# A change to a kernel

A Trainium2 kernel in raw Bass. Each change is traced through the code before it is run; then its result is given, and at the end why.

## The inputs

The reference program's inputs, by name, type and shape:

~~~text
dense_ctx: float32 [1024, 16]
ids: int32 [1024, 24]
tbl_0: float32 [1000, 16]
tbl_1: float32 [125000, 16]
tbl_2: float32 [125000, 16]
tbl_3: float32 [1250, 16]
tbl_4: float32 [1000, 16]
tbl_5: float32 [12500, 16]
tbl_6: float32 [1250, 16]
tbl_7: float32 [12500, 16]
tbl_8: float32 [1000, 16]
tbl_9: float32 [1250, 16]
tbl_10: float32 [1000, 16]
tbl_11: float32 [1250, 16]
tbl_12: float32 [12500, 16]
tbl_13: float32 [1250, 16]
tbl_14: float32 [1000, 16]
tbl_15: float32 [1250, 16]
tbl_16: float32 [1250, 16]
tbl_17: float32 [12500, 16]
tbl_18: float32 [1000, 16]
tbl_19: float32 [125000, 16]
tbl_20: float32 [125000, 16]
tbl_21: float32 [125000, 16]
tbl_22: float32 [1250, 16]
tbl_23: float32 [125000, 16]
W_top1: float32 [208, 512]
b_top1: float32 [512]
W_top2: float32 [512, 256]
b_top2: float32 [256]
W_top3: float32 [256, 1]
L0_rec_W0: float32 [576, 64]
L0_rec_W1: float32 [1536, 64]
L0_rec_W2: float32 [1536, 64]
~~~

## The kernel

This version passes the check below.

~~~python
from contextlib import ExitStack
import numpy as np
import concourse.bass as bass
from concourse import mybir
F32 = mybir.dt.float32
BF16 = mybir.dt.bfloat16
I32 = mybir.dt.int32
ALU = mybir.AluOpType
ACT = mybir.ActivationFunctionType
AX_X = mybir.AxisListType.X
P = 128
B, F, D = 1024, 24, 16
H = 64
TILES = B // P
COLS = D * P
BLK = 512
HALF = 2 * BLK
PARTS = 3
FP = PARTS * F
N1 = 512
N2 = 256
JS = F // 2 + 1
J_CHUNK = P // F
L1_CHUNKS = -(-JS // J_CHUNK)
L1_ROWS = [F * min(J_CHUNK, JS - J_CHUNK * c) for c in range(L1_CHUNKS)]
COMMON_ROWS = J_CHUNK * F
L2_CHUNKS = F // 2
SEL_L2 = 0
SEL_L1 = SEL_L2 + L2_CHUNKS * P
SEL_COMMON = SEL_L1 + L1_CHUNKS * COMMON_ROWS
SEL_FIELDS = SEL_COMMON + COMMON_ROWS
SEL_COLS = SEL_FIELDS + F
L2_ITEMS = [("L2", c, h) for c in range(L2_CHUNKS) for h in range(2)]
L1_ITEMS = [[("L1", c, h) for c in range(L1_CHUNKS)] for h in range(2)]
L2_BEFORE, L2_BETWEEN = 14, 4
FULL = (L2_ITEMS[:L2_BEFORE] + L1_ITEMS[0] + L2_ITEMS[L2_BEFORE:L2_BEFORE + L2_BETWEEN] + L1_ITEMS[1]
        + L2_ITEMS[L2_BEFORE + L2_BETWEEN:])
PER_STEP = len(FULL)
FIRST_ITEMS = L1_ITEMS[0] + L1_ITEMS[1]
PRO = len(FIRST_ITEMS)
LAG = 3
PAIR_BUFS = 6
COMMON_AT = (11, 12)
DMA_CHUNKS = [1, 3, 5, 7, 9, 11]
DMA_BUFS = 3
def by_dma(what):
    return what[0] == "L2" and what[1] in DMA_CHUNKS
def spread_list(items, commons):
    uses = []
    for n, what in enumerate(items):
        uses += [("common", h) for h in range(2) if commons and n == COMMON_AT[h]]
        if not by_dma(what):
            uses.append(("item", n))
    return uses
SPREADS = spread_list(FULL, True)
SPREADS_LAST = spread_list(L2_ITEMS, False)
SPLIT_AT = 5
SIDE = {5: ("x2t", 0), 6: ("x2t", 1), 7: ("xt", 0), 8: ("xt", 1), 10: ("gram", 0), 12: ("gram", 1),
        13: ("gram", 2), 15: ("gram", 3), 17: ("x0t", 0)}
SIDE_FIRST = {n: s for n, s in SIDE.items() if s[0] in ("xt", "x0t")}
SIDE_LAST = {n: s for n, s in SIDE.items() if s[0] != "xt"}
GK = 4
GROUPS = P // 8
NC = L2_CHUNKS + 1
def build_tower(nc, ids, tables, w0a, w0b, w1, w2, wt1a, wt1b, bt1, wt2, bt2, wt3, dense_t, sel_in,
                mask_in, ident_in, out):
    with ExitStack() as ctx:
        def sb(name, shape, dt=F32):
            return ctx.enter_context(nc.sbuf_tensor(name, shape, dt))
        def sem(name):
            return ctx.enter_context(nc.semaphore(name))
        sel = sb("sel", [FP, SEL_COLS], BF16)
        mask = sb("mask", [P, 8])
        ident = sb("ident", [P, P])
        ident_b = sb("ident_b", [P, P], BF16)
        w0_a = sb("w0_a", [COMMON_ROWS, L1_CHUNKS, H])
        w0_b = sb("w0_b", [COMMON_ROWS, L1_CHUNKS, H])
        w0 = sb("w0", [COMMON_ROWS, L1_CHUNKS, H])
        w1_sb = sb("w1_sb", [P, L2_CHUNKS, H])
        w2_sb = sb("w2_sb", [P, L2_CHUNKS, H])
        wt1a_sb = sb("wt1a_sb", [P, N1])
        wt1b_sb = sb("wt1b_sb", [H + D, N1])
        wt2_sb = sb("wt2_sb", [P, N1 // P, N2])
        wt3_sb = sb("wt3_sb", [P, N2 // P])
        bt1_sb = sb("bt1_sb", [P, N1 // P])
        bt2_sb = sb("bt2_sb", [P, N2 // P])
        ids_sb = sb("ids_sb", [P, TILES, F], I32)
        emb = [sb(f"emb{s}", [P, F * D]) for s in range(2)]
        rest = sb("rest", [P, F * D])
        parts = sb("parts", [P, D, FP], BF16)
        x0parts = [sb(f"x0parts{s}", [FP, COLS], BF16) for s in range(2)]
        common = sb("common", [COMMON_ROWS, COLS])
        x1 = [sb(f"x1_{s}", [P, COLS]) for s in range(2)]
        spread_in = [sb(f"spread_in{s}", [P, COLS]) for s in range(DMA_BUFS)]
        pairs = [sb(f"pairs{s}", [P, HALF]) for s in range(PAIR_BUFS)]
        x2 = sb("x2", [H, COLS])
        x2t = sb("x2t", [P, GROUPS, H])
        x0diag = sb("x0diag", [P, GROUPS, 2, 8, NC])
        gram = sb("gram", [P, NC, B])
        z1 = sb("z1", [P, 2 * TILES, BLK // D])
        zin_b = sb("zin_b", [H + D, B])
        h2 = sb("h2", [P, N2 // P, B])
        y = sb("y", [1, B])
        def h1(m):
            return x1[m // 2][:, (m % 2) * B:(m % 2 + 1) * B]
        x0_dram = [nc.dram_tensor(f"x0_dram{s}", (F, COLS), F32).ap() for s in range(2)]
        spread = [ctx.enter_context(nc.psum_tensor(f"spread{s}", [P, HALF], F32)) for s in range(2)]
        acc2 = ctx.enter_context(nc.psum_tensor("acc2", [P, 2, BLK], F32))
        acc1 = ctx.enter_context(nc.psum_tensor("acc1", [P, BLK], F32))
        misc = ctx.enter_context(nc.psum_tensor("misc", [P, BLK], F32))
        misc_b = misc[0:FP, :].bitcast(BF16)
        const_in = sem("const_in")
        mlp_in = sem("mlp_in")
        ids_in = sem("ids_in")
        const_done = sem("const_done")
        gathered = [sem(f"gathered{s}") for s in range(2)]
        split_step = sem("split_step")
        misc_ready = sem("misc_ready")
        misc_free = sem("misc_free")
        spread_ready = sem("spread_ready")
        common_done = sem("common_done")
        x0_stored = [sem(f"x0_stored{s}") for s in range(2)]
        spread_landed = [sem(f"spread_landed{s}") for s in range(DMA_BUFS)]
        pairs_done = sem("pairs_done")
        main_done = sem("main_done")
        x1_done = sem("x1_done")
        z1_done = sem("z1_done")
        x2_done = sem("x2_done")
        z_ready = sem("z_ready")
        z_fold = sem("z_fold")
        z_copied = sem("z_copied")
        mlp_ready = sem("mlp_ready")
        mlp_done = sem("mlp_done")
        stored = sem("stored")
        def item(i, n):
            return PRO + PER_STEP * i + n
        def uses_of(i):
            return SPREADS if has_next(i) else SPREADS_LAST
        def spread_number(i, use):
            return (2 + PRO) + len(SPREADS) * i + uses_of(i).index(use)
        def spread_slot(i, use):
            return uses_of(i).index(use) % 2
        def rounds(i):
            return 2 if isinstance(i, int) and i == 0 else 2 + len(SIDE_FIRST) + len(SIDE) * (i - 1)
        def side_of(i):
            if isinstance(i, int) and i == 0:
                return SIDE_FIRST
            if isinstance(i, int) and i == TILES - 1:
                return SIDE_LAST
            return SIDE
        def items_of(i):
            return L2_ITEMS if isinstance(i, int) and i == TILES - 1 else FULL
        def has_next(i):
            return not (isinstance(i, int) and i == TILES - 1)
        def has_last(i):
            return not (isinstance(i, int) and i == 0)
        def after(eng, s, value):
            if not (isinstance(value, int) and value <= 0):
                eng.wait_ge(s, value)
        def cols(h, half):
            return slice((2 * h + half) * BLK, (2 * h + half + 1) * BLK)
        def group_cols(t, k):
            return t[:, k * P:(k + 1) * P]
        def steps(eng, body):
            body(0, 0)
            with eng.Fori(0, (TILES - 2) // 2) as turn:
                body(turn * 2 + 1, 1)
                body(turn * 2 + 2, 0)
            body(TILES - 1, 1)
        block = ctx.enter_context(nc.Block())
        @block.sync
        def _(sp):
            sp.dma_start(ids_sb[:, :, :], ids.rearrange("(t p) f -> p t f", p=P)).then_inc(ids_in, 16)
            for dst, src in ((sel, sel_in), (ident, ident_in), (mask, mask_in), (w0_a, w0a), (w0_b, w0b),
                             (w1_sb, w1), (w2_sb, w2)):
                sp.dma_start(dst[:], src).then_inc(const_in, 16)
            for dst, src in ((wt1a_sb[:, :], wt1a), (wt1b_sb[:, :], wt1b), (wt2_sb[:, :, :], wt2), (wt3_sb[:, :], wt3),
                             (bt1_sb[:, :], bt1), (bt2_sb[:, :], bt2), (zin_b[H:H + D, :], dense_t)):
                sp.dma_start(dst, src).then_inc(mlp_in, 16)
            def load_spread(j, i, slot):
                c, buf = DMA_CHUNKS[j], j % DMA_BUFS
                items = items_of(i)
                if j >= DMA_BUFS:
                    sp.wait_ge(pairs_done, item(i, items.index(("L2", DMA_CHUNKS[j - DMA_BUFS], 1))) + 1)
                elif has_last(i):
                    sp.wait_ge(pairs_done, item(i, FULL.index(("L2", DMA_CHUNKS[j - DMA_BUFS], 1)) - PER_STEP) + 1)
                if j == 0:
                    sp.wait_ge(x0_stored[slot], (i - slot) * 8 + 16)
                for e in range(2):
                    sp.dma_start(spread_in[buf][e * H:(e + 1) * H, :],
                                 x0_dram[slot][2 * c + e:2 * c + e + 1, :].to_broadcast([H, COLS]))\
                        .then_inc(spread_landed[buf], 16)
            def body(i, slot):
                for j in range(len(DMA_CHUNKS)):
                    load_spread(j, i, slot)
            steps(sp, body)
            sp.wait_ge(mlp_done, 8 + 4 + 2)
            sp.dma_start(out.rearrange("b o -> o b"), y[:, :]).then_inc(stored, 16)
            sp.wait_ge(stored, 16)
        @block.gpsimd
        def _(pool):
            pool.wait_ge(ids_in, 16)
            for t in range(TILES):
                if t >= 2:
                    pool.wait_ge(split_step, 4 * (t - 1))
                e3 = emb[t % 2][:, :].rearrange("p (f d) -> p f d", f=F)
                for f in range(F):
                    pool.indirect_dma_start(
                        out=e3[:, f, :], out_offset=None, in_=tables[f],
                        in_offset=bass.IndirectOffsetOnAxis(ap=ids_sb[:, t, f:f + 1], axis=0),
                    ).then_inc(gathered[t % 2], 16)
        @block.vector
        def _(dve):
            dve.wait_ge(const_in, 16 * 7)
            dve.tensor_copy(ident_b[:, :], ident[:, :]).then_inc(const_done, 1)
            dve.tensor_tensor(w0[:, :, :], w0_a[:, :, :], w0_b[:, :, :], ALU.add).then_inc(const_done, 1)
            for k in range(GROUPS):
                last = dve.tensor_copy(x0diag[:, k, :, :, L2_CHUNKS],
                                       mask[:, :].rearrange("p (a b) -> p a b", a=1).to_broadcast([P, 2, 8]))
            last.then_inc(const_done, 1)
            def split(t, slot, before):
                src = emb[slot][:, :].rearrange("p (f d) -> p d f", f=F)
                r = rest[:, :].rearrange("p (d f) -> p d f", f=F)
                dve.wait_ge(gathered[slot], (t - slot) * (8 * F) + 16 * F)
                after(dve, misc_ready, before)
                dve.tensor_copy(parts[:, :, 0:F], src).then_inc(split_step, 1)
                dve.wait_ge(split_step, 4 * t + 1)
                dve.tensor_tensor(r, src, parts[:, :, 0:F], ALU.subtract).then_inc(split_step, 1)
                dve.wait_ge(split_step, 4 * t + 2)
                dve.tensor_copy(parts[:, :, F:2 * F], r).then_inc(split_step, 1)
                dve.wait_ge(split_step, 4 * t + 3)
                dve.tensor_tensor(parts[:, :, 2 * F:3 * F], r, parts[:, :, F:2 * F], ALU.subtract)\
                    .then_inc(split_step, 1)
            def product(number, what, source, slot, buf):
                layer, c, h = what
                rows = P if layer == "L2" else L1_ROWS[c]
                other = x1[slot] if layer == "L2" else common
                after(dve, main_done, number - PAIR_BUFS + 1)
                dve.tensor_tensor(pairs[buf][0:rows, :], source[0:rows, :],
                                  other[0:rows, h * HALF:(h + 1) * HALF], ALU.mult).then_inc(pairs_done, 1)
            def sum_x1(tile, h):
                dve.tensor_reduce(z1[:, bass.ds(tile * 2 + h, 1), :].rearrange("p a (k r) -> p (a k) r", r=8),
                                  acc1[:, :].rearrange("p (k d r) -> p k r d", d=D, r=8),
                                  AX_X, ALU.add).then_inc(z1_done, 1)
            split(0, 0, 0)
            for n, what in enumerate(FIRST_ITEMS):
                dve.wait_ge(common_done, what[2] + 1)
                if n == 5:
                    dve.wait_ge(x1_done, 1)
                dve.wait_ge(spread_ready, 2 + n + 1)
                product(n, what, spread[n % 2], 0, n % PAIR_BUFS)
                if n == 5:
                    sum_x1(0, 0)
            z_at0 = [n for n, w in enumerate(FULL) if w[0] == "L1" and w[2] == 0][-1] + LAG + 3
            def body(i, slot):
                for n, what in enumerate(items_of(i)):
                    layer, c, h = what
                    if n == SPLIT_AT and has_next(i):
                        split(i + 1, 1 - slot, last_transposes(i))
                    if c == 0 and layer == "L2":
                        dve.wait_ge(x1_done, 2 * i + h + 1)
                    if c == 0 and layer == "L1":
                        dve.wait_ge(common_done, 2 * (i + 1) + h + 1)
                    if n == z_at0 and has_next(i):
                        dve.wait_ge(x1_done, 2 * (i + 1) + 1)
                    if by_dma(what):
                        j = DMA_CHUNKS.index(c)
                        source = spread_in[j % DMA_BUFS][:, h * HALF:(h + 1) * HALF]
                        landed = len(DMA_CHUNKS) // DMA_BUFS * i + j // DMA_BUFS + 1
                        dve.wait_ge(spread_landed[j % DMA_BUFS], 32 * landed)
                    else:
                        source = spread[spread_slot(i, ("item", n))]
                        dve.wait_ge(spread_ready, spread_number(i, ("item", n)) + 1)
                    product(item(i, n), what, source, slot, n % PAIR_BUFS)
                    if n == 1:
                        sum_x1(i, 1)
                    if n == z_at0 and has_next(i):
                        sum_x1(i + 1, 0)
            def last_transposes(i):
                if isinstance(i, int) and i == 0:
                    return 2
                order = [s for _, s in sorted(SIDE.items())]
                done = order.index(("xt", 1)) + 1
                if isinstance(i, int) and i == 1:
                    return 2 + 2
                return rounds(i) - len(SIDE) + done
            steps(dve, body)
        @block.scalar
        def _(act):
            def copy(dst, src):
                return act.activation(dst, src, ACT.Copy)
            def take(number, what, slot, i):
                kind, r = what
                act.wait_ge(misc_ready, number + 1)
                if kind == "xt":
                    copy(x0parts[1 - slot][:, :].rearrange("p (k d r) -> p d k r", d=D, r=8)[:, r * 8:(r + 1) * 8],
                         misc_b.rearrange("p (d k r) -> p d k r", d=8, r=8)).then_inc(misc_free, 1)
                elif kind == "x0t":
                    x0 = misc[:, 0:GROUPS * F].rearrange("p (k e c) -> p k e c", k=GROUPS, e=2)
                    for b in range(8):
                        last = act.activation(x0diag[:, :, :, b, 0:L2_CHUNKS], x0, ACT.Copy, scale=mask[:, b:b + 1])
                    last.then_inc(misc_free, 1)
                elif kind == "x2t":
                    copy(x2t[:, r * 8:(r + 1) * 8, :], misc[:, :].rearrange("p (k h) -> p k h", k=8))\
                        .then_inc(misc_free, 1)
                else:
                    at = (i - 1) * P + r * GK * 8
                    copy(gram[:, :, bass.ds(at, GK * 8)],
                         misc[:, 0:GK * 8 * NC].rearrange("p (b c) -> p c b", c=NC)).then_inc(misc_free, 1)
            def take_common(number, buf, h, tile, slot):
                if h == 0:
                    after(act, x0_stored[1 - slot], (tile - 1 + slot) * 8)
                act.wait_ge(spread_ready, number + 1)
                copy(common[:, h * HALF:(h + 1) * HALF], spread[buf][0:COMMON_ROWS, :]).then_inc(common_done, 1)
                if h == 1:
                    act.wait_ge(common_done, 2 * tile + 2)
                    act.dma_start(x0_dram[slot], common[0:F, :]).then_inc(x0_stored[slot], 16)
            def take_x1(last_item, h, slot):
                act.wait_ge(main_done, last_item + 1)
                for half in range(2):
                    for dup in range(2):
                        last = copy(x1[slot][dup * H:(dup + 1) * H, cols(h, half)], acc1[half * H:(half + 1) * H, :])
                last.then_inc(x1_done, 1)
            def take_x2(last_item, h):
                act.wait_ge(main_done, last_item + 1)
                for half in range(2):
                    last = copy(x2[:, cols(h, half)], acc2[half * H:(half + 1) * H, h, :])
                last.then_inc(x2_done, 1)
            act.wait_ge(const_in, 16 * 7)
            take(0, ("xt", 0), 1, 0)
            take(1, ("xt", 1), 1, 0)
            for h in range(2):
                take_common(h, h, h, 0, 0)
            for h in range(2):
                take_x1(3 * h + 2, h, 0)
            def last_l1(h):
                return [n for n, w in enumerate(FULL) if w[0] == "L1" and w[2] == h][-1]
            def body(i, slot):
                side = side_of(i)
                if has_last(i):
                    take_x2(item(i, -2), 0)
                    take_x2(item(i, -1), 1)
                at = {}
                rnd = 0
                for n in range(len(items_of(i)) + LAG):
                    if n in side:
                        take(rounds(i) + rnd, side[n], slot, i)
                        rnd += 1
                    if has_next(i):
                        for h in range(2):
                            if n == COMMON_AT[h]:
                                use = ("common", h)
                                take_common(spread_number(i, use), spread_slot(i, use), h, i + 1, 1 - slot)
                        for h in range(2):
                            if n == last_l1(h) + LAG:
                                take_x1(item(i, last_l1(h)), h, 1 - slot)
            steps(act, body)
            act.wait_ge(main_done, item(TILES - 1, len(L2_ITEMS)))
            for h in range(2):
                for half in range(2):
                    last = copy(x2[:, cols(h, half)], acc2[half * H:(half + 1) * H, h, :])
                last.then_inc(x2_done, 1)
            base = rounds(TILES - 1) + len(SIDE_LAST)
            for r, what in enumerate([("x2t", 0), ("x2t", 1)] + [("gram", r) for r in range(4)]):
                take(base + r, what, 0, TILES)
            act.wait_ge(z1_done, 2 * TILES)
            for half in range(2):
                copy(zin_b[0:H, :].rearrange("p (t e b) -> p e t b", e=2, b=BLK // D)[:, half],
                     z1[half * H:(half + 1) * H, :, :]).then_inc(z_copied, 1)
            act.wait_ge(z_fold, 1)
            for b in range(2):
                copy(gram[H:P, L2_CHUNKS, b * BLK:(b + 1) * BLK], acc1[b * H:(b + 1) * H, :]).then_inc(z_copied, 1)
            for n in range(8):
                m, b = n // 2, n % 2
                act.wait_ge(mlp_ready, n + 1)
                if n == 0:
                    act.wait_ge(mlp_in, 16 * 7)
                act.activation(h1(m)[:, b * BLK:(b + 1) * BLK], spread[n % 2][:, 0:BLK], ACT.Relu,
                               bias=bt1_sb[:, m:m + 1]).then_inc(mlp_done, 1)
            for n in range(4):
                m, b = n // 2, n % 2
                act.wait_ge(mlp_ready, 8 + n + 1)
                act.activation(h2[:, m, b * BLK:(b + 1) * BLK], spread[n % 2][:, 0:BLK], ACT.Relu,
                               bias=bt2_sb[:, m:m + 1]).then_inc(mlp_done, 1)
            for b in range(2):
                act.wait_ge(mlp_ready, 12 + b + 1)
                copy(y[:, b * BLK:(b + 1) * BLK], spread[b][0:1, 0:BLK]).then_inc(mlp_done, 1)
        @block.tensor
        def _(pe):
            def spread_x0(first, rows, src, h, ring):
                for half in range(2):
                    last = pe.matmul(spread[ring][0:rows, half * BLK:(half + 1) * BLK], sel[:, first:first + rows],
                                     src[:, cols(h, half)], start=True, stop=True)
                last.then_inc(spread_ready, 1)
            def spread_item(what, x0, x0_next, ring):
                layer, c, h = what
                if layer == "L2":
                    spread_x0(SEL_L2 + c * P, P, x0, h, ring)
                else:
                    spread_x0(SEL_L1 + c * COMMON_ROWS, L1_ROWS[c], x0_next, h, ring)
            def contract(number, what, tile, buf):
                layer, c, h = what
                if c == 0 and layer == "L2":
                    after(pe, x2_done, 2 * (tile - 1) + h + 1)
                if c == 0 and layer == "L1":
                    after(pe, z1_done, 2 * tile + h)
                pe.wait_ge(pairs_done, number + 1)
                chunks = L2_CHUNKS if layer == "L2" else L1_CHUNKS
                for half in range(2):
                    rows = P if layer == "L2" else L1_ROWS[c]
                    w = w1_sb[:, c, :] if layer == "L2" else w0[0:rows, c, :]
                    acc = acc2[half * H:(half + 1) * H, h, :] if layer == "L2" else acc1[half * H:(half + 1) * H, :]
                    last = pe.matmul(acc, w, pairs[buf][0:rows, half * BLK:(half + 1) * BLK],
                                     start=(c == 0), stop=(c == chunks - 1))
                last.then_inc(main_done, 1)
            def side_waits(number, what, i):
                after(pe, misc_free, number)
                if what[0] == "x2t":
                    pe.wait_ge(x2_done, 2 * i)
            def side_round(number, what, slot, i):
                kind, r = what
                if kind == "xt":
                    pe.wait_ge(split_step, 4 * (i + 1) + 4)
                    for d in range(8):
                        last = pe.transpose(misc_b[:, d * P:(d + 1) * P], parts[:, r * 8 + d, :], ident_b[:, :])
                elif kind == "x0t":
                    for k in range(GROUPS):
                        last = pe.matmul(misc[:, k * F:(k + 1) * F], group_cols(x0parts[slot][:, :], k),
                                         sel[:, SEL_FIELDS:SEL_FIELDS + F], start=True, stop=True)
                elif kind == "x2t":
                    for k in range(8):
                        last = pe.transpose(misc[:, k * H:(k + 1) * H], group_cols(x2[:, :], r * 8 + k),
                                            ident[0:H, 0:H])
                else:
                    for k in range(GK):
                        for e in range(2):
                            last = pe.matmul(misc[e * H:(e + 1) * H, k * 8 * NC:(k + 1) * 8 * NC],
                                             x2t[:, r * GK + k, :], x0diag[:, r * GK + k, e, :, :],
                                             start=True, stop=True)
                last.then_inc(misc_ready, 1)
            pe.wait_ge(const_done, 3)
            side_round(0, ("xt", 0), 1, -1)
            side_waits(1, ("xt", 1), -1)
            side_round(1, ("xt", 1), 1, -1)
            pe.wait_ge(misc_free, 2)
            for h in range(2):
                spread_x0(SEL_COMMON, COMMON_ROWS, x0parts[0], h, h)
            for n, what in enumerate(FIRST_ITEMS):
                if n < 2:
                    pe.wait_ge(common_done, n + 1)
                else:
                    pe.wait_ge(pairs_done, n - 1)
                spread_item(what, None, x0parts[0], n % 2)
                if n >= 2:
                    contract(n - 2, FIRST_ITEMS[n - 2], 0, (n - 2) % PAIR_BUFS)
            for n in range(PRO - 2, PRO):
                contract(n, FIRST_ITEMS[n], 0, n % PAIR_BUFS)
            def body(i, slot):
                side = side_of(i)
                items = items_of(i)
                rnd = 0
                uses = uses_of(i)
                for n, what in enumerate(items):
                    late = n in side and side[n][0] == "x2t"
                    if n in side:
                        side_waits(rounds(i) + rnd, side[n], i)
                        if not late:
                            side_round(rounds(i) + rnd, side[n], slot, i)
                    todo = [("common", h) for h in range(2) if has_next(i) and n == COMMON_AT[h]]
                    todo += [] if by_dma(what) else [("item", n)]
                    for use in todo:
                        q = uses.index(use)
                        if q < 2 and not has_last(i):
                            pe.wait_ge(pairs_done, item(i, q - 2) + 1)
                        elif q < 2:
                            pe.wait_ge(pairs_done, item(i, SPREADS[q - 2][1] - PER_STEP) + 1)
                        elif uses[q - 2][0] == "item":
                            pe.wait_ge(pairs_done, item(i, uses[q - 2][1]) + 1)
                        else:
                            pe.wait_ge(common_done, 2 + 2 * i + uses[q - 2][1] + 1)
                        buf = spread_slot(i, use)
                        if use[0] == "common":
                            if use[1] == 0:
                                order = [s for _, s in sorted(side.items())]
                                pe.wait_ge(misc_free, rounds(i) + order.index(("xt", 1)) + 1)
                            spread_x0(SEL_COMMON, COMMON_ROWS, x0parts[1 - slot], use[1], buf)
                        else:
                            spread_item(what, x0parts[slot], x0parts[1 - slot], buf)
                    if n >= LAG:
                        old = items[n - LAG]
                        contract(item(i, n - LAG), old, i if old[0] == "L2" else i + 1, (n - LAG) % PAIR_BUFS)
                    elif has_last(i):
                        contract(item(i, n - LAG), FULL[n - LAG], i - 1, (n - LAG) % PAIR_BUFS)
                    if late:
                        side_round(rounds(i) + rnd, side[n], slot, i)
                    rnd += n in side
            steps(pe, body)
            count = len(L2_ITEMS)
            for n in range(count - LAG, count):
                contract(item(TILES - 1, n), L2_ITEMS[n], TILES - 1, n % PAIR_BUFS)
            pe.wait_ge(x2_done, 2 * TILES)
            base = rounds(TILES - 1) + len(SIDE_LAST)
            side_waits(base, ("x2t", 0), TILES)
            side_round(base, ("x2t", 0), 0, TILES)
            side_waits(base + 1, ("x2t", 1), TILES)
            side_round(base + 1, ("x2t", 1), 0, TILES)
            pe.wait_ge(misc_free, base + 2)
            for r in range(4):
                side_waits(base + 2 + r, ("gram", r), TILES)
                side_round(base + 2 + r, ("gram", r), 0, TILES)
            pe.wait_ge(misc_free, base + 6)
            for c in range(L2_CHUNKS):
                for b in range(2):
                    last = pe.matmul(acc1[b * H:(b + 1) * H, :], w2_sb[:, c, :], gram[:, c, b * BLK:(b + 1) * BLK],
                                     start=(c == 0), stop=(c == L2_CHUNKS - 1))
            last.then_inc(z_fold, 1)
            pe.wait_ge(mlp_in, 16 * 7)
            pe.wait_ge(z_copied, 4)
            for n in range(8):
                m, b = n // 2, n % 2
                if n >= 2:
                    pe.wait_ge(mlp_done, n - 1)
                bank = spread[n % 2][:, 0:BLK]
                pe.matmul(bank, wt1b_sb[:, m * P:(m + 1) * P], zin_b[:, b * BLK:(b + 1) * BLK], start=True, stop=False)
                pe.matmul(bank, wt1a_sb[:, m * P:(m + 1) * P], gram[:, L2_CHUNKS, b * BLK:(b + 1) * BLK],
                          start=False, stop=True).then_inc(mlp_ready, 1)
            pe.wait_ge(mlp_done, 8)
            for n in range(4):
                m, b = n // 2, n % 2
                if n >= 2:
                    pe.wait_ge(mlp_done, 8 + n - 1)
                for k in range(N1 // P):
                    last = pe.matmul(spread[n % 2][:, 0:BLK], wt2_sb[:, k, m * P:(m + 1) * P],
                                     h1(k)[:, b * BLK:(b + 1) * BLK], start=(k == 0), stop=(k == N1 // P - 1))
                last.then_inc(mlp_ready, 1)
            pe.wait_ge(mlp_done, 12)
            for b in range(2):
                for k in range(N2 // P):
                    last = pe.matmul(spread[b][0:1, 0:BLK], wt3_sb[:, k:k + 1], h2[:, k, b * BLK:(b + 1) * BLK],
                                     start=(k == 0), stop=(k == N2 // P - 1))
                last.then_inc(mlp_ready, 1)
def selectors():
    sel = np.zeros((PARTS, F, SEL_COLS), mybir.dt.np(BF16))
    for c in range(L2_CHUNKS):
        for m in range(P):
            sel[:, 2 * c + m // H, SEL_L2 + c * P + m] = 1
    for c in range(L1_CHUNKS):
        for m in range(L1_ROWS[c]):
            sel[:, (m % F + J_CHUNK * c + m // F) % F, SEL_L1 + c * COMMON_ROWS + m] = 1
    for m in range(COMMON_ROWS):
        sel[:, m % F, SEL_COMMON + m] = 1
    for m in range(F):
        sel[:, 2 * (m % L2_CHUNKS) + m // L2_CHUNKS, SEL_FIELDS + m] = 1
    return sel.reshape(FP, SEL_COLS)
def layer1_rows(w):
    w = w.reshape(F, F, H)
    a = np.zeros((L1_CHUNKS, J_CHUNK, F, H), w.dtype)
    b = np.zeros((L1_CHUNKS, J_CHUNK, F, H), w.dtype)
    for j in range(JS):
        for f in range(F):
            g = (f + j) % F
            a[j // J_CHUNK, j % J_CHUNK, f] = w[f, g]
            if 0 < j < F // 2:
                b[j // J_CHUNK, j % J_CHUNK, f] = w[g, f]
    return [np.ascontiguousarray(x.reshape(L1_CHUNKS, COMMON_ROWS, H).transpose(1, 0, 2)) for x in (a, b)]
def kernel(**inputs):
    import concourse.bacc as bacc
    from concourse.bass_utils import run_bass_kernel_spmd
    x = {k: np.asarray(v) for k, v in inputs.items()}
    w0a, w0b = layer1_rows(x["L0_rec_W0"])
    wt1 = x["W_top1"]
    group = np.arange(P)[:, None] % 8 == np.arange(8)[None, :]
    arrays = {
        "ids": x["ids"],
        "w0a": w0a,
        "w0b": w0b,
        "w1": x["L0_rec_W1"].reshape(L2_CHUNKS, P, H).transpose(1, 0, 2),
        "w2": x["L0_rec_W2"].reshape(L2_CHUNKS, P, H).transpose(1, 0, 2),
        "wt1a": wt1[H:3 * H],
        "wt1b": np.concatenate([wt1[0:H], wt1[3 * H:]]),
        "bt1": x["b_top1"].reshape(N1 // P, P).T,
        "wt2": x["W_top2"].reshape(N1 // P, P, N2).transpose(1, 0, 2),
        "bt2": x["b_top2"].reshape(N2 // P, P).T,
        "wt3": x["W_top3"].reshape(N2 // P, P).T,
        "dense_t": x["dense_ctx"].T,
        "sel": selectors(),
        "mask": group.astype(np.float32),
        "ident": np.eye(P, dtype=np.float32),
    }
    for f in range(F):
        arrays[f"tbl_{f}"] = x[f"tbl_{f}"]
    arrays = {k: np.ascontiguousarray(v) for k, v in arrays.items()}
    nc = bacc.Bacc("TRN2", target_bir_lowering=False, num_devices=1)
    ap = {k: nc.dram_tensor(f"in_{k}", v.shape, mybir.dt.from_np(v.dtype), kind="ExternalInput").ap()
          for k, v in arrays.items()}
    out = nc.dram_tensor("out_y", (B, 1), F32, kind="ExternalOutput").ap()
    build_tower(nc, ap["ids"], [ap[f"tbl_{f}"] for f in range(F)], ap["w0a"], ap["w0b"], ap["w1"],
                ap["w2"], ap["wt1a"], ap["wt1b"], ap["bt1"], ap["wt2"], ap["bt2"], ap["wt3"], ap["dense_t"],
                ap["sel"], ap["mask"], ap["ident"], out)
    got = run_bass_kernel_spmd(nc, [{f"in_{k}": v for k, v in arrays.items()}], core_ids=[0])
    return got.results[0]["out_y"]
~~~

## The check

Each version is built for the chip and then run in the instruction-level simulator with its race detector on. The run must end, and the outputs must be finite and agree with the reference within bounds. A version can fail by a data race, a semaphore race, a deadlock, NaN or inf, wrong values, a read of memory that it has not written, or a refusal by the build. The simulator fills memory that was never written with NaN and refuses most reads of bytes that still belong to an earlier tile. The race detector takes semaphore waits and drains, with what follows from them, as order. Queue order serves between TensorE's matmuls and transposes, except in the row-tile case below; on another engine it does not order a compute instruction's write after an earlier compute instruction's read, whatever the distance. It also counts as data races, when nothing orders them, two engines on one PSUM bank and 32-partition quadrant, reads included; two matmuls from different row tiles of one tiling mode into one bank and quadrant; and two Pool instructions in which different Q7 cores both read or both write the same 16 partitions, the cores being counted from each operand's start partition. A wait on an engine's compute instruction covers its earlier compute instructions. Most reads of SBUF or PSUM bytes last written under another tensor's name are refused, padding included.

## Change 1, to the kernel above

~~~diff
--- before.py
+++ after.py
@@ -41,7 +41,7 @@
 LAG = 3
 PAIR_BUFS = 6
 COMMON_AT = (11, 12)
-DMA_CHUNKS = [1, 3, 5, 7, 9, 11]
+DMA_CHUNKS = [c for c in range(L2_CHUNKS) if c % 4]
 DMA_BUFS = 3
 def by_dma(what):
     return what[0] == "L2" and what[1] in DMA_CHUNKS
@@ -55,8 +55,8 @@
 SPREADS = spread_list(FULL, True)
 SPREADS_LAST = spread_list(L2_ITEMS, False)
 SPLIT_AT = 5
-SIDE = {5: ("x2t", 0), 6: ("x2t", 1), 7: ("xt", 0), 8: ("xt", 1), 10: ("gram", 0), 12: ("gram", 1),
-        13: ("gram", 2), 15: ("gram", 3), 17: ("x0t", 0)}
+SIDE = {4: ("x2t", 0), 5: ("x2t", 1), 7: ("xt", 0), 9: ("xt", 1), 10: ("gram", 0), 13: ("gram", 1),
+        15: ("gram", 2), 16: ("gram", 3), 18: ("x0t", 0)}
 SIDE_FIRST = {n: s for n, s in SIDE.items() if s[0] in ("xt", "x0t")}
 SIDE_LAST = {n: s for n, s in SIDE.items() if s[0] != "xt"}
 GK = 4
@@ -93,7 +93,7 @@
         x1 = [sb(f"x1_{s}", [P, COLS]) for s in range(2)]
         spread_in = [sb(f"spread_in{s}", [P, COLS]) for s in range(DMA_BUFS)]
         pairs = [sb(f"pairs{s}", [P, HALF]) for s in range(PAIR_BUFS)]
-        x2 = sb("x2", [H, COLS])
+        x2 = sb("x2", [P, 2, BLK])
         x2t = sb("x2t", [P, GROUPS, H])
         x0diag = sb("x0diag", [P, GROUPS, 2, 8, NC])
         gram = sb("gram", [P, NC, B])
@@ -301,8 +301,8 @@
                         last = act.activation(x0diag[:, :, :, b, 0:L2_CHUNKS], x0, ACT.Copy, scale=mask[:, b:b + 1])
                     last.then_inc(misc_free, 1)
                 elif kind == "x2t":
-                    copy(x2t[:, r * 8:(r + 1) * 8, :], misc[:, :].rearrange("p (k h) -> p k h", k=8))\
-                        .then_inc(misc_free, 1)
+                    copy(x2t[:, r * 8:(r + 1) * 8, :].rearrange("p (e k) h -> p k e h", e=2),
+                         misc[:, :].rearrange("p (k e h) -> p k e h", k=4, e=2)).then_inc(misc_free, 1)
                 else:
                     at = (i - 1) * P + r * GK * 8
                     copy(gram[:, :, bass.ds(at, GK * 8)],
@@ -323,9 +323,7 @@
                 last.then_inc(x1_done, 1)
             def take_x2(last_item, h):
                 act.wait_ge(main_done, last_item + 1)
-                for half in range(2):
-                    last = copy(x2[:, cols(h, half)], acc2[half * H:(half + 1) * H, h, :])
-                last.then_inc(x2_done, 1)
+                copy(x2[:, h, :], acc2[:, h, :]).then_inc(x2_done, 1)
             act.wait_ge(const_in, 16 * 7)
             take(0, ("xt", 0), 1, 0)
             take(1, ("xt", 1), 1, 0)
@@ -357,9 +355,7 @@
             steps(act, body)
             act.wait_ge(main_done, item(TILES - 1, len(L2_ITEMS)))
             for h in range(2):
-                for half in range(2):
-                    last = copy(x2[:, cols(h, half)], acc2[half * H:(half + 1) * H, h, :])
-                last.then_inc(x2_done, 1)
+                copy(x2[:, h, :], acc2[:, h, :]).then_inc(x2_done, 1)
             base = rounds(TILES - 1) + len(SIDE_LAST)
             for r, what in enumerate([("x2t", 0), ("x2t", 1)] + [("gram", r) for r in range(4)]):
                 take(base + r, what, 0, TILES)
@@ -428,9 +424,8 @@
                         last = pe.matmul(misc[:, k * F:(k + 1) * F], group_cols(x0parts[slot][:, :], k),
                                          sel[:, SEL_FIELDS:SEL_FIELDS + F], start=True, stop=True)
                 elif kind == "x2t":
-                    for k in range(8):
-                        last = pe.transpose(misc[:, k * H:(k + 1) * H], group_cols(x2[:, :], r * 8 + k),
-                                            ident[0:H, 0:H])
+                    for k in range(4):
+                        last = pe.transpose(misc[:, k * P:(k + 1) * P], group_cols(x2[:, r, :], k), ident[:, :])
                 else:
                     for k in range(GK):
                         for e in range(2):
~~~

### Trace

1. The hunks in order.
- `DMA_CHUNKS` becomes [1,2,3,5,6,7,9,10,11]. This touches `by_dma`, `SPREADS`, `SPREADS_LAST`, the `spread` slots, `spread_in`, `spread_landed` and `load_spread`.
- `SIDE` keys move to 4, 5, 7, 9, 10, 13, 15, 16, 18. This touches `misc`, `misc_ready`, `misc_free`, `x2t`, `x0diag`, `x0parts`.
- `x2` becomes [128, 2, 512] fp32, a smaller tile.
- The "x2t" copy in `take` gets new views.
- `take_x2` and the tail copy take all of `acc2[:, h, :]` in one instruction, with one increment of `x2_done` each.
- The "x2t" transposes become four 128×128 ones into `misc`.

2. The item lists. `FULL` has 30 items: n=0..13 are L2 c=0..6, n=14..16 L1 h0, n=17..20 L2 c=7,8, n=21..23 L1 h1, n=24..29 L2 c=9,10,11. The non-DMA L2 chunks are 0, 4, 8. `SPREADS` is q0 item 0, q1 item 1, q2 item 8, q3 item 9, q4 common 0, q5 common 1, q6..8 items 14..16, q9,10 items 19,20, q11..13 items 21..23. That is 14 entries, an even count, so slot q%2 keeps alternating across tiles. `SPREADS_LAST` is items 0, 1, 8, 9, 16, 17.

3. Are the `spread` slots reused too early? For q≥2 TensorE waits on the product or `common_done` of use q−2, which held the same slot. For q<2 it waits on `SPREADS[-2]` = item 22 (q12, slot 0) and `SPREADS[-1]` = item 23 (q13, slot 1) of the previous tile, which match. In tile 0 the waits are on items 4 and 5 of the prologue, slots 0 and 1. The MLP writes `spread` after `z_copied` 4, which follows `main_done` of the last item and hence every product.

4. `spread_landed` counts: `landed = 9 // 3 * i + j // 3 + 1`, three loads per buffer per tile at 32 each. Tile 0, j=8 (buf 2) waits for 96. Tile 7, j=0 waits for 32·22. A reload of buffer j%3 waits on `pairs_done` for chunk j−3, h=1. For j<3 the index −3..−1 gives chunks 9, 10, 11 of the previous tile (j=6,7,8, bufs 0,1,2), the right holders. Each semaphore therefore has one pair of DMAs in flight, and the wait covers both.

5. `x0_dram[slot]` overwrite. ScalarE stores tile i+1 into `x0_dram[1-slot]` at n=12 of body i. Tile i−1's loads read that tensor. The store follows `spread_ready` for common h=1 of body i. TensorE issued that spread after `contract(item(i,8))`, which waited on `pairs_done` past all of tile i−1's products, and those waited on every landing. The store is ordered.

6. Deadlock across SP, VectorE and TensorE? SP load j needs the product of chunk j−3 only. Product n needs `main_done` for contract n−6, issued at TensorE step n−3. TensorE step n needs product n−3. The spread waits point backwards: step 8 needs product 0, step 19 needs product 15, step 21 needs product 19, whose spread came at step 19. No cycle forms.

7. The side rounds and liveness. At step 7 TensorE waits on `split_step`. VectorE splits before product 5, after `misc_ready` of the previous tile's ("xt",1). `last_transposes` gives `rounds(i) - 9 + 4` for i≥2, and 4 for i=1, since the order of kinds is unchanged. `x2_done` 2i at step 4 needs contract `item(i,-1)`, issued at step 2. ScalarE's order is rounds at 4, 5, 7, 9, 10, commons at 11 and 12, rounds at 13, 15, 16, 18, `take_x1` at 19 and 26. Each waits on something TensorE issues at the same step or earlier. TensorE's step-11 wait for `misc_free` through ("xt",1) is met by ScalarE at n=9. VectorE at n=14 needs `common_done`, produced at steps 11 and 12. Contract 21 (step 24) needs `z1_done` from VectorE's n=22, which needs `take_x1` h0, which needs round 18 and contract 16 (step 19). All of these are reachable. In the last tile the largest key, 18, is below 24.

8. Do the gram rounds read `x2t` after both copies? ("gram",0) at step 10 waits for `misc_free` ≥ its number, which covers both "x2t" takes. In tile 7 the order is x2t, x2t, gram, with the same cover. The next "x2t" take follows later `misc_ready` values, hence the gram matmuls. `x0diag` is rewritten by the "x0t" take at 18, after `misc_ready` of a round that TensorE issued behind ("gram",3). The next grams wait on `misc_free` beyond it.

9. `x0parts[slot]` is read by "x0t" at step 18 and by spreads up to step 20. It is rewritten by the "xt" take in body i+1, after a later `misc_ready` from TensorE; that wait covers TensorE's earlier instructions. In tile 7 the reads at steps 16 to 18 meet no later writer.

10. `common` overwrite. The take at n=11 of body i follows a spread issued after contract `item(i,7)`, so after the L1 products of body i−1. Closed by `pe.wait_ge(pairs_done, number + 1)`.

11. `x2` layout. `acc2[half*64+hh, h, j]` holds column (2h+half)·512+j, so group g = 8h + 4·half + k, where k = j//128. Now `x2[half*64+hh, r, k*128+p]`, once transposed, lands at `misc[p, k*128 + half*64 + hh]`, which is the view "(k e h)" with e = half. The destination "p (e k) h" with e=2 addresses group r·8 + 4e + k. The two agree. Both operands have three free dimensions [4,2,64], and the earlier "xt" copy has three as well. Four transposes of 128 fp32 columns fill the 512-column bank, with fp32 in and out, and `ident` is the full 128×128.

12. The `acc2` read. `acc2[:, h, :]` is one bank, all four quadrants. The copy waits for `main_done` of chunk 11 for that h, and the increment sits on the last matmul. The Trainium skill, "PSUM — Partial Sum Buffer", states that matmuls complete in program order, so both halves are done. TensorE may still write h=1 while h=0 is read, but that is the other bank. The next write to bank h waits for `x2_done ≥ 2(i−1)+h+1`, still two increments per tile. All 128 partitions were written.

13. The `x2` overwrite. `take_x2` in body i+1 waits on `main_done` for a contract issued after body i's transposes at steps 4 and 5. The tail copies wait on tile 7's last contract. The transposes read after `pe.wait_ge(x2_done, 2 * i)`, and `x2` is first written in body 1, before step 4's round.

14. `misc` sharing. Each round waits `misc_free ≥ number` before writing, including the late ones, whose wait precedes the contract. At step 5 that means round 4's take, which depends only on step 4.

15. No fault was found. The riskiest new access is the reload of `spread_in` across the tile boundary with nine chunks, closed by the `pairs_done` wait on `DMA_CHUNKS[j - DMA_BUFS]`. Next comes the permuted `x2t` copy, whose indices match by step 11. The forecast is a pass.

Verdict before the run: it passes the check (chance of passing: 88 in 100).

### Result

The version passed the check.

## Why change 1 passed

A near version failed with a data race:

~~~text
PsumBankConflict: PSUM bank conflict (core 0): PE WRITE(misc) and the earlier PE WRITE(misc) both use PSUM bank 7, partitions 0-31, and nothing orders them: the earlier instruction is PE instruction #190 and engine PE is only synchronized with PE instructions through #180. PSUM collision: two Tensor Engine matmuls from different row tiles (stationary operands at SBUF partitions 0 and 64, tiling mode 64x128) write the same PSUM bank quadrant (partitions 0-127 and 0-127) without ordering. The PE array runs different row tiles of one tiling mode concurrently; on trn2 this is NRT error 1004 (PSUM_COLLISION) at 4 or more fp32 columns per matmul and silently wrong sums at 1-2 columns.
[cut]
~~~

From that version to this one:

~~~diff
--- before.py
+++ after.py
@@ -42,5 +42,5 @@
 PAIR_BUFS = 6
 COMMON_AT = (11, 12)
-DMA_CHUNKS = [1, 3, 5, 7, 9, 11]
+DMA_CHUNKS = [c for c in range(L2_CHUNKS) if c % 4]
 DMA_BUFS = 3
 def by_dma(what):
@@ -302,6 +302,6 @@
                     last.then_inc(misc_free, 1)
                 elif kind == "x2t":
-                    copy(x2t[:, r * 8:(r + 1) * 8, :], misc[:, :].rearrange("p (k h) -> p k h", k=8))\
-                        .then_inc(misc_free, 1)
+                    copy(x2t[:, r * 8:(r + 1) * 8, :].rearrange("p (e k) h -> p k e h", e=2),
+                         misc[:, :].rearrange("p (k e h) -> p k e h", k=4, e=2)).then_inc(misc_free, 1)
                 else:
                     at = (i - 1) * P + r * GK * 8
@@ -425,8 +425,6 @@
                                          sel[:, SEL_FIELDS:SEL_FIELDS + F], start=True, stop=True)
                 elif kind == "x2t":
-                    for k in range(8):
-                        rows = slice(k // 4 * H, (k // 4 + 1) * H)
-                        last = pe.transpose(misc[:, k * H:(k + 1) * H], group_cols(x2[rows, r, :], k % 4),
-                                            ident[rows, rows])
+                    for k in range(4):
+                        last = pe.transpose(misc[:, k * P:(k + 1) * P], group_cols(x2[:, r, :], k), ident[:, :])
                 else:
                     for k in range(GK):
~~~

The riskiest place is the "x2t" round, once `x2` became `[P, 2, BLK]` with half of its data on partitions 64 to 127. The deciding rule comes from the message and from the Trainium skill, "PSUM — Partial Sum Buffer", which agree: queue order does not protect two TensorE writes from different row tiles of one tiling mode into one bank and quadrant.

The near version sliced `rows = slice(k // 4 * H, (k // 4 + 1) * H)`. Transposes k=0..3 took operands at partition 0 and k=4..7 at partition 64, the "0 and 64, tiling mode 64x128" of the message. All eight wrote `misc`, bank 7, with no wait between them. The pair is likely k=4 and one of k=0..3. The kernel before the change also issued eight transposes, but all from partitions 0 to 63, one row tile.

The line that keeps this version right is `pe.transpose(misc[:, k * P:(k + 1) * P], group_cols(x2[:, r, :], k), ident[:, :])`. Each of the four spans all 128 partitions, so there is one row tile and queue order serves. The columns then arrive as (k e h), and the view "p (e k) h -> p k e h" puts them at group 8r + 4e + k. This version was not run on the chip.

The trace in hindsight. The forecast was right, but the trace never tested the row-tile rule. Step 11 came closest: it noted the full 128×128 `ident` and matched the indices, without asking whether consecutive transposes into `misc` share a row tile. Step 15 ranked the `spread_in` reload as riskiest and omitted this risk.

Step 6 is false in "needs the product of chunk j−3 only": load j=0 also waits on `sp.wait_ge(x0_stored[slot], (i - slot) * 8 + 16)`. Step 7 is false for the run in "and 4 for i=1": `steps` reaches tile 1 inside `eng.Fori`, where `i` is a loop value and not a Python int, so the branch for 1 is not taken and the formula gives 5 - 9 + 4 = 0. The order there comes from VectorE's earlier `spread_ready` waits in body 1, which cover body 0's "xt" transposes. These counts recount correctly: 14 entries in `SPREADS`, 96, 32·22, `take_x1` at 19 and 26. The pass shows, for the simulator, that the three-dimension copy views build and the nine-chunk schedule ends.

To carry over. When a change moves a matmul or transpose operand onto other partitions, list the start partition and row count of the SBUF operands behind each TensorE write into one PSUM bank. Writes from different row tiles of one tiling mode into one bank and quadrant need a wait or an explicit drain between them, unless they are moved to separate banks or quadrants or onto one row tile, while full 128-row operands stay in queue order.
